# A change to a kernel

A Trainium2 kernel in raw Bass. Each change is traced through the code before it is run; then its result is given, and at the end why.

## The inputs

From the reference program:

~~~python
kernel_name = 'mk_adaln_ffn_d2_seqx_r4_3d198b'
~~~

The reference program's inputs, by name, type and shape:

~~~text
x: float32 [32, 64, 1024]
cond_128: float32 [32, 128]
fside_S_0: float32 [64]
L0_cond_W0: float32 [128, 128]
L0_cond_b0: float32 [128]
L0_cond_W1: float32 [128, 128]
L0_cond_b1: float32 [128]
L0_cond_W2: float32 [128, 8]
L0_cond_b2: float32 [8]
L0_cond_weight: float32 [8, 64, 64, 1]
L0_cond_bias_k: float32 [8, 64]
L0_ffn_weight: float32 [1024, 1024]
L0_ffn_bias: float32 [1024]
L0_ffn_gate_w: float32 [8, 1024]
L0_ffn_in_channel_scale: float32 [8, 1024]
L0_ffn_out_channel_scale: float32 [8, 1024]
L1_cond_weight: float32 [64, 16, 9]
L1_cond_c_weight: float32 [64, 128]
L1_ffn_W: float32 [1024, 1024]
L1_ffn_b: float32 [1024]
L1_ffn_Wq: float32 [256, 1024]
L1_ffn_Wk: float32 [256, 1024]
L1_ffn_A: float32 [8, 16, 1024]
L1_ffn_Bm: float32 [8, 1024, 16]
~~~

## The kernel

This version passes the check below. Parts that the changes do not touch are left out, as marked.

~~~python
from contextlib import ExitStack
import concourse.bass as bass
from concourse import mybir
F32 = mybir.dt.float32
F32R = mybir.dt.float32r
ALU = mybir.AluOpType
ACT = mybir.ActivationFunctionType
AX = mybir.AxisListType
P = 128
B, S, H = 32, 64, 1024
TILES = B * S // P
PAIRS = TILES // 2
L8 = H // P
HALF = 512
E = 8
K8 = 8
R = 16
DK = 32
GROUPS, CG, TAPS = 4, 16, 9
NBG = 2 * GROUPS
NB = P + 1
NQK = 2 * E * DK
# ... lines 23 to 36 stand in the diff
def adaln_ffn_kernel(nc, x, consts, rows, mix, wsign, scales, bias0, toep, wearly, wlate, bm, bias1, out):
    x1_dram = nc.dram_tensor("x1_scratch", (TILES * P, H), F32, kind="Internal").ap()
    rows_dram = nc.dram_tensor("token_rows_scratch", (2, B, S), F32, kind="Internal").ap()
    aggb_row = rows_dram[0:1].rearrange("a b s -> a (b s)")
    ctx_row = rows_dram[1:2].rearrange("a b s -> a (b s)")
    ctx = ExitStack()
    with ctx:
        def sb(name, shape, dt=F32):
            return ctx.enter_context(nc.sbuf_tensor(name, shape, dt))
        def sem(name):
            return ctx.enter_context(nc.semaphore(name))
        def sems(name):
            return [sem(f"{name}{p}") for p in range(2)]
        cst = sb("cst", [P, C_END])
        rws = sb("rws", [64, R_END])
        late = sb("late", [P, 2 * L8 * HALF], F32R)
        early = sb("early", [P, 2, L8, NW], F32R)
        lora = sb("lora", [P, 2, H], F32R)
        band = sb("band", [P, 2 * GROUPS, P])
        late_raw = sb("late_raw", [P, 2, H])
# ... lines 57 to 68 stand in the diff
        routing = sb("routing", [P, P])
# ... lines 70 to 75 stand in the diff
        hid = sb("hid", [P, 2, B])
        att = sb("att", [B, 64])
        att_t = sb("att_t", [K8, B])
# ... lines 79 to 87 stand in the diff
        att_rep = qk[0:K8, :, :].rearrange("k a n -> k (a n)").rearrange("k (b r) -> k b r", b=4)
# ... lines 89 to 101 stand in the diff
        stage_hi = sems("stage_hi")
        stage_lo = sems("stage_lo")
        rows_stored = sem("rows_stored")
        mlp_done = sem("mlp_done")
        mlp_act = sem("mlp_act")
        ctx_done = sem("ctx_done")
# ... lines 108 to 110 left out
        att_t_ready = sem("att_t_ready")
        aggb_done = sem("aggb_done")
        tok_rows_ready = sem("tok_rows_ready")
# ... lines 114 to 117 left out
        first_rows_done = sem("first_rows_done")
        first_rows_ready = sem("first_rows_ready")
# ... lines 120 to 131 stand in the diff
        gate_rcp = sem("gate_rcp")
        routing_ready = sem("routing_ready")
# ... lines 134 to 137 left out
        out_scale_done = sem("out_scale_done")
        u_ready = sem("u_ready")
        u_hi = sem("u_hi")
        u_lo = sem("u_lo")
        ffn0_done = sem("ffn0_done")
        out_scale_ready = sem("out_scale_ready")
        scaled = sem("scaled")
        xb_ready = sem("xb_ready")
        x1_ready = sem("x1_ready")
        x1_stored = sems("x1_stored")
# ... lines 148 to 150 left out
        z_biased = sem("z_biased")
        z_hi = sem("z_hi")
        z_lo = sem("z_lo")
# ... lines 154 to 167 left out
        late_loaded = [sem(f"late_loaded{k}") for k in range(4)]
# ... lines 169 to 175 left out
        def tile_rows(dram, t):
            return dram[bass.ds(t * P, P), :]
        @block.sync
        def _(sp):
            def load_x(i, p):
                sp.dma_start(xs[:, p, :], tile_rows(x, 2 * i + p)).then_inc(x_loaded[p], 16)
            def load_row(row, i, p, loaded):
                src = row[0:1, bass.ds((2 * i + p) * P, P)]
# ... lines 184 to 234 stand in the diff
                half = L8 // 2
                for lo in range(2):
                    for l in range(half):
                        part = (lo * half + l) * CG
                        at = 1 - lo
                        sp.dma_start(raw[part:part + CG, p, :, at:at + P],
                                     src[(1 - lo) * half + l]).then_inc(raw_loaded[p], 16)
# ... lines 242 to 252 stand in the diff
                sp.wait_ge(x1_stored[p], 16 * PAIRS)
                load_resid(0, p)
            def store_out(i, p, both):
                sp.wait_ge(out_ready, both)
                sp.dma_start(tile_rows(out, 2 * i + p), resid[:, p, :]).then_inc(out_stored[p], 16)
            with sp.Fori(0, PAIRS - 1) as i:
                for p in range(2):
                    both = 4 * i + 2 * p + 2
# ... lines 261 to 267 left out
            for h in range(2):
                sp.wait_ge(out_ready, 4 * last + 3 + h)
                cols = slice(h * HALF, (h + 1) * HALF)
                sp.dma_start(tile_rows(out, TILES - 1)[:, cols], resid[:, 1, cols]).then_inc(out_stored[1], 16)
            for p in range(2):
                sp.wait_ge(out_stored[p], 16 * (PAIRS + p))
# ... lines 274 to 317 stand in the diff
                        made = mm(bank[2 + h][:, c * P:(c + 1) * P], scale_w[rows, c * P:(c + 1) * P],
                                  routing_t[rows, :], start=True, stop=True)
                        if c == 3:
                            made.then_inc(in_scale_done, 1)
                    if c < 2:
                        rows = slice(64 + 32 * c, 96 + 32 * c)
                        mm(bank[6 + c][:, :], routing_t[rows, :], scale_w[rows, :], start=True,
                           stop=True).then_inc(out_scale_done, 1)
            def ffn0_step(i, p, k, first_tile=False):
                h, c, a = k // 16, k % 16 // 8 * 4 + k % 4, k % 8 // 4
                if k in (0, 8):
                    pe.wait_ge(u_hi, 4 * i + 2 * p + 1 + k // 8)
                if k in (4, 12):
                    pe.wait_ge(u_lo, 4 * i + 2 * p + 1 + k // 8)
                if k % 16 == 0 and not first_tile:
                    pe.wait_ge(scaled, 4 * i + 2 * p - 1 + h)
                if first_tile and h == 0 and a == 0:
                    pe.wait_ge(signs_ready, c + 1)
                last = mm(bank[4 + h][:, :], parts[:, p, a, c, :], signs[:, c, h * HALF:(h + 1) * HALF],
# ... lines 337 to 369 stand in the diff
                    for s in range(2):
                        last = mm(bank[n // 4][:, (n % 4) * P:(n % 4 + 1) * P], raw[:, p, n, s:s + P],
# ... lines 372 to 437 left out
            pe.wait_ge(out_ready, 4 * last_i)
            period1(last_i, 1, None, None)
# ... lines 440 to 445 stand in the diff
                do(hid[:, k, :], bank[0][:, k * B:(k + 1) * B], ACT.Gelu,
                   bias=cst[:, C_B0 + k:C_B0 + k + 1]).then_inc(mlp_act, 1)
# ... lines 448 to 465 stand in the diff
            def spread_routing(i, p):
                act.wait_ge(gate_rcp, 2 * i + p + 1)
                do(routing[:, :].rearrange("p (a e) -> p a e", e=E),
                   gate[:, 8:16].rearrange("p (a e) -> p a e", a=1).broadcast_to([P, P // E, E]), ACT.Copy,
                   scale=gate[:, 4:5]).then_inc(routing_ready, 1)
# ... lines 471 to 515 stand in the diff
                do(wlate_s[:, 0, 2 * k:2 * k + 2, :].rearrange("p c n -> p (c n)"), late_src[k],
                   ACT.Copy).then_inc(late_hi, 1)
            def period1(i, p, ni, q):
                nq, n0 = NQK // 2, NH - NQK // 2
                act.wait_ge(qk_done, 4 * i + 2 * p + 1)
                do(qk[:, 0, 0:n0], bank[2][:, nq:NH], ACT.Copy).then_inc(k_copied, 1)
                act.wait_ge(qk_done, 4 * i + 2 * p + 2)
                do(qk[:, 0, n0:nq], bank[3][:, 0:nq - n0], ACT.Copy).then_inc(k_copied, 1)
                act.wait_ge(score_max, 4 * i + 2 * p + 2)
# ... lines 525 to 535 stand in the diff
            last = PAIRS - 1
            period1(last, 0, last, 1)
            period1(last, 1, None, None)
        @block.vector
        def _(dve):
# ... lines 541 to 550 stand in the diff
            v.tensor_reduce(att[:, 8:9], att[:, 0:K8], AX.X, ALU.max, negate=True).then_inc(att_step, 1)
            dve.wait_ge(att_exp, 1)
# ... lines 553 to 556 left out
            v.tensor_tensor(att_tiles, att[:, 32:32 + K8].rearrange("b (t k) -> b t k", t=1).broadcast_to([B, TILES, K8]),
                            rws[0:B, R_TILE:R_TILE + P].rearrange("b (t k) -> b t k", t=TILES), ALU.mult).then_inc(att_tiled, 1)
            dve.wait_ge(att_spread, 1)
            v.tensor_copy(att_bc[:, :, :].rearrange("p t k -> p (t k)"), bank[2][:, 0:P]).then_inc(att_bc_ready, 1)
# ... lines 561 to 599 stand in the diff
                v.scalar_tensor_tensor(routing_t[:, :], routing_hi[:, :].bitcast(F32), cst[:, C_RLO:C_RLO + 1],
                                       bank[3][:, 0:P], ALU.mult, ALU.add).then_inc(routing_split, 1)
# ... lines 602 to 614 stand in the diff
                dve.wait_ge(out_scale_ready, 4 * i + 2 * p + h + 1)
                o = os_sb[:, h * HALF:(h + 1) * HALF]
# ... lines 617 to 656 stand in the diff
                dve.wait_ge(late_hi, k + 1)
                cols = slice(2 * k, 2 * k + 2)
                hi, lo = (wlate_s[:, a, cols, :].rearrange("p c n -> p (c n)") for a in range(2))
                v.tensor_tensor(lo, late_src[k], hi.bitcast(F32), ALU.subtract).then_inc(late_lo, 1)
            rest_of_late(1)
            rest_of_late(3)
            def period1(i, p, ni, q):
# ... lines 664 to 680 left out
                if ni is not None:
                    add_context(ni, q, (0,))
                dve.wait_ge(wh_hi, t1)
# ... lines 684 to 692 stand in the diff
                    o = resid[:, p, h * HALF:(h + 1) * HALF]
                    v.tensor_tensor(o, bank[4 + 2 * p + h][:, :], o, ALU.add).then_inc(out_ready, 1)
# ... lines 695 to 697 left out
            period1(last, 0, last, 1)
            period1(last, 1, None, None)
# ... lines 700 to 735 stand in the diff
                g.tensor_tensor(lo, late_src[k], hi.bitcast(F32), ALU.subtract).then_inc(late_lo, 1)
            pool.wait_ge(bias1_loaded, 16)
# ... lines 738 to 746 left out
def lay_out(a):
# ... lines 748 to 752 left out
    turned = lambda w: w.reshape(w.shape[0], P, L8).transpose(1, 2, 0)
    consts = z(P, C_END)
    consts[:, C_W0:C_W0 + P] = f["L0_cond_W0"]
    consts[:, C_W1:C_W1 + P] = f["L0_cond_W1"]
    consts[:, C_W2:C_W2 + K8] = f["L0_cond_W2"]
    consts[:, C_CW:C_CW + S] = f["L1_cond_c_weight"].T
# ... lines 759 to 765 stand in the diff
    rows[0:B, R_FS:R_FS + S] = f["fside_S_0"]
    rows[0:K8, R_BK:R_BK + S] = f["L0_cond_bias_k"]
# ... lines 768 to 776 left out
    wsign = turned(perm(f["L0_ffn_weight"], 0))
# ... lines 778 to 787 left out
    bm = perm(f["L1_ffn_Bm"], 1).transpose(0, 2, 1).reshape(NA, H)
    return dict(x=perm(f["x"], 2).reshape(TILES * P, H), consts=consts, rows=rows, mix=mix, wsign=wsign,
                scales=scales, bias0=perm(f["L0_ffn_bias"], 0)[None], toep=toep, wearly=wearly,
                wlate=w1[:, :, HALF:], bm=bm, bias1=perm(f["L1_ffn_b"], 0)[None])
def kernel(**inputs):
    import numpy as np
    import concourse.bacc as bacc
    from concourse.bass_utils import run_bass_kernel_spmd
    nc = bacc.Bacc("TRN2", target_bir_lowering=False, num_devices=1)
    given = lay_out(inputs)
    arrays, args = {}, []
    for name in _INS:
        a = np.ascontiguousarray(given[name])
        arrays[f"in_{name}"] = a
# ... lines 802 to 807 left out
~~~

## The check

Each version is built for the chip and then run in the instruction-level simulator with its race detector on. The run must end, and the outputs must be finite and agree with the reference within bounds. A version can fail by a data race, a semaphore race, a deadlock, NaN or inf, wrong values, a read of memory that it has not written, or a refusal by the build. The simulator fills memory that was never written with NaN and refuses most reads of bytes that still belong to an earlier tile. The race detector takes semaphore waits and drains, with what follows from them, as order. Queue order serves between TensorE's matmuls and transposes, except in the row-tile case below; on another engine it does not order a compute instruction's write after an earlier compute instruction's read, whatever the distance. It also counts as data races, when nothing orders them, two engines on one PSUM bank and 32-partition quadrant, reads included; two matmuls from different row tiles of one tiling mode into one bank and quadrant; and two Pool instructions in which different Q7 cores both read or both write the same 16 partitions, the cores being counted from each operand's start partition. A wait on an engine's compute instruction covers its earlier compute instructions. Most reads of SBUF or PSUM bytes last written under another tensor's name are refused, padding included.

## Change 1, to the kernel above

~~~diff
--- before.py
+++ after.py
@@ -23,14 +23,15 @@
 NA = E * R
 NH = (NQK + NA) // 2
 NW = 2 * NH + HALF
-C_W0, C_W1, C_W2 = 0, 128, 256
-C_CW, C_CT, C_B0, C_B1 = 264, 328, 360, 361
-C_GATE, C_ID = 362, 426
-C_RLO, C_SLO, C_SSG = 554, 555, 556
-C_END = 557
+EP = 32
+C_W0, C_CT, C_B0, C_B1 = 0, 128, 160, 161
+C_W1, C_W2, C_CW = 162, 290, 298
+C_GATE, C_ID, C_SEL = 362, 618, 746
+C_RLO, C_SLO, C_SSG = 754, 755, 756
+C_END = 757
 PRODUCTS = ((0, 0), (0, 1), (1, 0))
-LOGITS_AT, TURN_AT, SCALES_AT, CONV0_AT = 12, 20, 26, 8
-SIGNS_FIRST = 6
+TURN_AT, BLOCK_AT, SUM_AT, CONV0_AT = 7, 18, 26, 8
+SIGNS_FIRST = 4
 LORA_AT = 11
 R_B2, R_FS, R_BK = 0, 8, 72
 R_HALF, R_TILE, R_END = 136, 264, 392
@@ -57,12 +58,13 @@
         stage = sb("stage", [P, 2, NW])
         scale_w = sb("scale_w", [P, HALF], F32R)
         parts = sb("parts", [P, 2, 2, L8, P], F32R)
-        work = sb("work", [P, 4, H])
+        y_t = sb("y_t", [P, 2, L8, P])
+        work = sb("work", [P, 3, H])
         xs = sb("xs", [P, 2, H])
         raw = sb("raw", [P, 2, NBG, NB])
         mix_w = sb("mix_w", [P, S, K8])
         weighted = sb("weighted", [P, S, K8])
-        agg = sb("agg", [P, 2, P])
+        agg = sb("agg", [P, 2, S])
         att_bc = sb("att_bc", [P, TILES, K8])
         bias_bc = sb("bias_bc", [P, H])
         row_bc = sb("row_bc", [P, 2, P])
@@ -70,6 +72,7 @@
         routing_hi = sb("routing_hi", [P, P], F32R)
         routing_t = sb("routing_t", [P, P], F32R)
         gate = sb("gate", [P, 64])
+        logits_t = sb("logits_t", [P, P])
         qk = sb("qk", [P, 2, NQK // 2])
         wh = sb("wh", [P, NA])
         wh_t = sb("wh_t", [P, 2, P], F32R)
@@ -79,9 +82,9 @@
         tok_rows = sb("tok_rows", [B, 2, S])
         signs = late[:, :].rearrange("p (c n) -> p c n", c=L8)
         wlate_s = late[:, :].rearrange("p (a c n) -> p a c n", a=2, c=L8)
-        y_t = work[:, 0, :].rearrange("p (c t) -> p c t", c=L8)
-        os_sb = work[:, 1, :]
-        resid = work[:, 2:4, :]
+        z_t = y_t[:, 0, :, :]
+        os_sb = work[:, 0, :]
+        resid = work[:, 1:3, :]
         sign_src = [stage[:, 0, 0:H], stage[:, 1, 0:H], late_raw[:, 0, :], late_raw[:, 1, :], os_sb,
                     band[:, :, :].rearrange("p a n -> p (a n)"), resid[:, 0, :], resid[:, 1, :]]
         att_tiles = wh[0:B, :].rearrange("b (t k) -> b t k", t=TILES)
@@ -89,13 +92,14 @@
         late_src = [late_raw[:, 0, :], late_raw[:, 1, :], stage[:, 1, 0:H], xs[:, 0, :]]
         ident = cst[:, C_ID:C_ID + P]
         bank = [ctx.enter_context(nc.psum_tensor(f"bank{k}", [P, HALF], F32)) for k in range(8)]
-        consts_loaded = sem("consts_loaded")
+        consts_loaded = [sem(f"consts_loaded{k}") for k in range(3)]
         rows_loaded = sem("rows_loaded")
         mix_loaded = sem("mix_loaded")
         scales_loaded = sem("scales_loaded")
         bias0_loaded = sem("bias0_loaded")
         bias1_loaded = sem("bias1_loaded")
         x_loaded = sems("x_loaded")
+        x_again_loaded = sems("x_again_loaded")
         aggb_loaded = sems("aggb_loaded")
         ctx_loaded = sems("ctx_loaded")
         stage_loaded = sems("stage_loaded")
@@ -120,12 +124,13 @@
         sign_loaded = [sem(f"sign_loaded{c}") for c in range(L8)]
         signs_ready = sem("signs_ready")
         agg_weighted = sem("agg_weighted")
-        agg_zeroed = sem("agg_zeroed")
         agg_ready = sem("agg_ready")
         scale_hi = sem("scale_hi")
         scale_ready = sem("scale_ready")
         y_done = sem("y_done")
         y_biased = sem("y_biased")
+        logits_made = sem("logits_made")
+        logits_copied = sem("logits_copied")
         logits_done = sem("logits_done")
         gate_max = sem("gate_max")
         gate_exp = sem("gate_exp")
@@ -184,51 +189,76 @@
                 sp.dma_start(row_bc[:, p, :], src.broadcast_to([P, P])).then_inc(loaded[p], 16)
             def load_stage(p, src, n):
                 sp.dma_start(stage[:, p, 0:n], src).then_inc(stage_loaded[p], 16)
-            sp.dma_start(cst[:, :], consts).then_inc(consts_loaded, 16)
+            def load_consts(k, lo, hi):
+                sp.dma_start(cst[:, lo:hi], consts[:, lo:hi]).then_inc(consts_loaded[k], 16)
+            def load_sign(c):
+                sp.dma_start(sign_src[c], wsign[:, c, :]).then_inc(sign_loaded[c], 16)
+            load_consts(0, C_W0, C_W1)
             sp.dma_start(rws[:, :], rows).then_inc(rows_loaded, 16)
+            load_consts(2, C_GATE, C_END)
             load_x(0, 0)
+            for c in range(3):
+                load_sign(c)
             sp.dma_start(bias_bc[:, 0:HALF], scales).then_inc(scales_loaded, 16)
+            load_sign(3)
             load_x(0, 1)
-            for c in range(L8):
-                sp.dma_start(sign_src[c], wsign[:, c, :]).then_inc(sign_loaded[c], 16)
+            for c in range(4, L8):
+                load_sign(c)
+            sp.wait_ge(tok_rows_ready, 2)
+            sp.dma_start(rows_dram.rearrange("a b s -> b a s"), tok_rows[:, :, :]).then_inc(rows_stored, 16)
+            def load_next(i, p, biased):
+                sp.wait_ge(y_biased, biased)
+                load_x(i, p)
+                load_row(aggb_row, i, p, aggb_loaded)
+            def load_again(i, p):
+                sp.dma_start(resid[:, p, :], tile_rows(x, 2 * i + p)).then_inc(x_again_loaded[p], 16)
+            sp.wait_ge(rows_stored, 16)
+            load_next(1, 0, 2)
+            for p in range(2):
+                sp.wait_ge(signs_ready, 7 + p)
+                load_again(0, p)
             sp.wait_ge(scale_ready, 1)
             sp.dma_start(bias_bc[:, :], bias0.broadcast_to([P, H])).then_inc(bias0_loaded, 16)
-            sp.wait_ge(tok_rows_ready, 2)
-            sp.dma_start(rows_dram.rearrange("a b s -> b a s"), tok_rows[:, :, :]).then_inc(rows_stored, 16)
+            load_next(1, 1, 4)
             late_pairs = wlate.rearrange("q (k c) n -> k q (c n)", c=2)
-            sp.wait_ge(signs_ready, 1)
+            load_stage(1, bm, H)
             load_stage(0, wearly[:, 0, :], NW)
-            sp.wait_ge(signs_ready, 2)
-            load_stage(1, bm, H)
+            load_next(2, 0, 6)
             for k in range(2):
-                sp.wait_ge(signs_ready, 3 + k)
                 sp.dma_start(late_raw[:, k, :], late_pairs[k]).then_inc(late_loaded[k], 16)
-            sp.wait_ge(signs_ready, 6)
             sp.dma_start(band[:, :, :].rearrange("p a n -> p (a n)"), toep).then_inc(band_loaded, 16)
-            sp.wait_ge(rows_stored, 16)
-            def store_x1(i, p, both):
-                sp.wait_ge(x1_ready, both)
+            def store_x1(i, p):
+                sp.wait_ge(x1_ready, 4 * i + 2 * p + 2)
                 sp.dma_start(tile_rows(x1_dram, 2 * i + p), resid[:, p, :]).then_inc(x1_stored[p], 16)
-            def load_next(i, p, both):
-                sp.wait_ge(xb_ready, both)
-                sp.wait_ge(y_biased, both)
-                load_x(i + 1, p)
-                load_row(aggb_row, i + 1, p, aggb_loaded)
-            with sp.Fori(0, PAIRS - 1) as i:
-                load_next(i, 0, 4 * i + 2)
-                store_x1(i, 0, 4 * i + 2)
-                load_next(i, 1, 4 * i + 4)
+            def replace_x1(i, p):
+                store_x1(i, p)
+                sp.wait_ge(x1_stored[p], 16 * (i + 1))
+                load_again(i + 1, p)
+            def next_chunk(i):
                 sp.wait_ge(stage_hi[0], i + 1)
                 sp.wait_ge(stage_lo[0], i + 1)
                 load_stage(0, wearly[:, bass.ds(i + 1, 1), :].rearrange("p a n -> p (a n)"), NW)
-                store_x1(i, 1, 4 * i + 4)
+            with sp.Fori(0, PAIRS - 3) as i:
+                load_next(i + 2, 1, 4 * i + 8)
+                replace_x1(i, 0)
+                next_chunk(i)
+                load_next(i + 3, 0, 4 * i + 10)
+                replace_x1(i, 1)
+            late_i, last = PAIRS - 3, PAIRS - 1
+            load_next(last, 1, 4 * late_i + 8)
+            replace_x1(late_i, 0)
+            next_chunk(late_i)
+            replace_x1(late_i, 1)
             sp.wait_ge(stage_hi[1], 1)
             sp.wait_ge(stage_lo[1], 1)
             sp.dma_start(stage[:, 1, 0:H], late_pairs[2]).then_inc(late_loaded[2], 16)
-            last = PAIRS - 1
+            sp.wait_ge(y_done, 2 * TILES - 2)
+            sp.dma_start(xs[:, 0, :], late_pairs[3]).then_inc(late_loaded[3], 16)
             for p in range(2):
                 sp.wait_ge(y_biased, 4 * last + 2 * p + 2)
                 load_row(ctx_row, 0, p, ctx_loaded)
+            replace_x1(last - 1, 0)
+            next_chunk(last - 1)
             def load_raw(i, p):
                 sp.wait_ge(x1_stored[p], 16 * (i + 1))
                 src = tile_rows(x1_dram, 2 * i + p).rearrange("(n c) (l q) -> l c n q", c=CG, l=L8)
@@ -242,11 +272,11 @@
             sp.wait_ge(pads_zeroed, 2)
             load_raw(0, 0)
             load_raw(0, 1)
+            replace_x1(last - 1, 1)
             sp.wait_ge(xb_ready, 2 * TILES)
             sp.dma_start(bias_bc[:, :], bias1.broadcast_to([P, H])).then_inc(bias1_loaded, 16)
-            sp.dma_start(xs[:, 0, :], late_pairs[3]).then_inc(late_loaded[3], 16)
-            store_x1(last, 0, 4 * last + 2)
-            store_x1(last, 1, 4 * last + 4)
+            store_x1(last, 0)
+            store_x1(last, 1)
             def load_resid(i, p):
                 sp.dma_start(resid[:, p, :], tile_rows(x1_dram, 2 * i + p)).then_inc(resid_loaded[p], 16)
             for p in range(2):
@@ -274,44 +304,63 @@
         @block.tensor
         def _(pe):
             mm = nc.tensor.matmul
-            pe.wait_ge(consts_loaded, 16)
+            pe.wait_ge(consts_loaded[0], 16)
             mm(bank[0][:, 0:B], cst[:, C_W0:C_W0 + P], cst[:, C_CT:C_CT + B], start=True, stop=True).then_inc(mlp_done, 1)
-            mm(bank[1][0:B, 0:S], cst[:, C_CT:C_CT + B], cst[:, C_CW:C_CW + S], start=True, stop=True).then_inc(ctx_done, 1)
+            pe.wait_ge(consts_loaded[1], 16)
             pe.wait_ge(mlp_act, 1)
             mm(bank[0][:, B:2 * B], cst[:, C_W1:C_W1 + P], hid[:, 0, :], start=True, stop=True).then_inc(mlp_done, 1)
             pe.wait_ge(mlp_act, 2)
             mm(bank[2][0:B, 0:K8], hid[:, 1, :], cst[:, C_W2:C_W2 + K8], start=True, stop=True).then_inc(mlp_done, 1)
+            mm(bank[7][0:B, 0:S], cst[:, C_CT:C_CT + B], cst[:, C_CW:C_CW + S], start=True, stop=True).then_inc(ctx_done, 1)
+            pe.wait_ge(consts_loaded[2], 16)
             pe.wait_ge(att_tiled, 1)
             mm(bank[2][:, 0:P], rws[0:B, R_HALF:R_HALF + P], wh[0:B, :], start=True, stop=True).then_inc(att_spread, 1)
             nc.tensor.transpose(bank[3][0:K8, 0:B], att[:, 32:32 + K8], ident[0:B, 0:B]).then_inc(att_turned, 1)
             bias_k = rws[0:K8, R_BK:R_BK + S]
+            pe.wait_ge(att_t_ready, 1)
+            mm(bank[5][0:B, 0:S], att_t[:, :], bias_k, start=True, stop=True).then_inc(aggb_done, 1)
             pe.wait_ge(att_rep_ready, 1)
             for b in range(4):
                 last = mm(bank[4][:, b * S:(b + 1) * S], att_rep[:, b, :], bias_k, start=True, stop=True)
             last.then_inc(first_rows_done, 1)
-            pe.wait_ge(att_t_ready, 1)
-            mm(bank[5][0:B, 0:S], att_t[:, :], bias_k, start=True, stop=True).then_inc(aggb_done, 1)
-            def product_y(i, p):
+            def product_y(i, p, first_tile=False):
                 pe.wait_ge(x_loaded[p], 16 * (i + 1))
-                pe.wait_ge(agg_ready, 4 * i + 2 * p + 2)
-                for h in range(2):
-                    for c in range(4):
-                        at = (4 * h + c) * P
-                        last = mm(bank[h][:, c * P:(c + 1) * P], xs[:, p, at:at + P],
-                                  agg[:, p, :], start=True, stop=True)
-                    last.then_inc(y_done, 1)
-            def product_logits(i, p):
+                pe.wait_ge(agg_ready, 2 * i + p + 1)
+                if not first_tile:
+                    pe.wait_ge(y_biased, 4 * i + 2 * p)
                 for c in range(L8):
-                    if c % 4 == 0:
-                        pe.wait_ge(y_biased, 4 * i + 2 * p + 1 + c // 4)
-                    last = mm(bank[2][:, 0:E], y_t[:, c, :], cst[:, C_GATE + c * E:C_GATE + (c + 1) * E],
-                              start=(c == 0), stop=(c == L8 - 1))
-                last.then_inc(logits_done, 1)
-            def turn_routing(i, p):
+                    for b in range(2):
+                        for g in range(2):
+                            at = c * P + g * S
+                            rows = slice(b * S, (b + 1) * S)
+                            made = mm(bank[b][g * S:(g + 1) * S, c * S:(c + 1) * S], xs[rows, p, at:at + S],
+                                      agg[rows, p, :], start=True, stop=True)
+                        if c == L8 - 1:
+                            made.then_inc(y_done, 1)
+            def product_logits(i, p, first_tile=False):
+                pe.wait_ge(y_biased, 4 * i + 2 * p + 2)
+                if not first_tile:
+                    pe.wait_ge(gate_exp, 2 * i + p)
+                for c in range(L8):
+                    at = slice(EP * (c % 4), EP * (c % 4) + EP)
+                    made = mm(bank[2][at, 0:P], cst[:, C_GATE + c * EP:C_GATE + (c + 1) * EP], y_t[:, p, c, :],
+                              start=(c < 4), stop=(c >= 4))
+                made.then_inc(logits_made, 1)
+            def sum_logits(i, p, first_tile=False):
+                pe.wait_ge(logits_copied, 2 * i + p + 1)
+                if not first_tile:
+                    pe.wait_ge(u_ready, 4 * i + 2 * p - 1)
+                mm(bank[2][:, 0:E], logits_t[:, :], cst[:, C_SEL:C_SEL + E], start=True, stop=True).then_inc(logits_done, 1)
+            def turn_routing(i, p, first_tile=False):
                 pe.wait_ge(routing_ready, 2 * i + p + 1)
+                if not first_tile:
+                    pe.wait_ge(u_ready, 4 * i + 2 * p)
                 nc.tensor.transpose(bank[3][:, 0:P], routing[:, :], ident).then_inc(routing_turned, 1)
-            def product_scales(i, p):
+            def product_scales(i, p, first_tile=False, copied=1):
                 pe.wait_ge(routing_split, 2 * i + p + 1)
+                pe.wait_ge(logits_copied, 2 * i + p + copied)
+                if not first_tile:
+                    pe.wait_ge(out_scale_ready, 4 * i + 2 * p)
                 for c in range(4):
                     for h in range(2):
                         rows = slice(32 * h, 32 * h + 32)
@@ -337,33 +386,50 @@
                           start=(k % 16 == 0), stop=(k % 16 == 15))
                 if k % 16 == 15:
                     last.then_inc(ffn0_done, 1)
-            product_y(0, 0)
-            product_logits(0, 0)
+            product_y(0, 0, True)
+            product_logits(0, 0, True)
             product_y(0, 1)
+            sum_logits(0, 0, True)
+            turn_routing(0, 0, True)
             pe.wait_ge(scale_ready, 1)
-            turn_routing(0, 0)
-            product_scales(0, 0)
-            def period0(i, p, ni, q, first_tile=False):
-                if not first_tile:
-                    pe.wait_ge(y_biased, 4 * i + 2 * p + 2)
-                    product_y(ni, q)
+            product_scales(0, 0, True)
+            def period0(i, p, one, two=None, three=None):
                 for k in range(32):
-                    if k == LOGITS_AT:
-                        pe.wait_ge(u_ready, 4 * i + 2 * p + 2)
-                        product_logits(ni, q)
                     if k == TURN_AT:
-                        turn_routing(ni, q)
-                    if k == SCALES_AT:
-                        pe.wait_ge(out_scale_ready, 4 * i + 2 * p + 2)
-                        product_scales(ni, q)
-                    ffn0_step(i, p, k, first_tile)
-            period0(0, 0, 0, 1, True)
-            period0(0, 1, 1, 0)
-            with pe.Fori(1, PAIRS - 1) as i:
-                period0(i, 0, i, 1)
-                period0(i, 1, i + 1, 0)
+                        turn_routing(*one)
+                    if k == BLOCK_AT:
+                        if two:
+                            product_logits(*two)
+                        if three:
+                            product_y(*three)
+                        product_scales(*one, copied=2 if two else 1)
+                    if k == SUM_AT and two:
+                        sum_logits(*two)
+                    ffn0_step(i, p, k)
+            for k in range(32):
+                if k == 6:
+                    pe.wait_ge(u_ready, 1)
+                    product_logits(0, 1)
+                if k == 10:
+                    sum_logits(0, 1)
+                    product_y(1, 0)
+                if k == 16:
+                    turn_routing(0, 1)
+                if k == 22:
+                    product_logits(1, 0)
+                    product_y(1, 1)
+                    product_scales(0, 1, copied=2)
+                if k == 28:
+                    sum_logits(1, 0)
+                ffn0_step(0, 0, k, True)
+            period0(0, 1, (1, 0), (1, 1), (2, 0))
+            with pe.Fori(1, PAIRS - 2) as i:
+                period0(i, 0, (i, 1), (i + 1, 0), (i + 1, 1))
+                period0(i, 1, (i + 1, 0), (i + 1, 1), (i + 2, 0))
             last_i = PAIRS - 1
-            period0(last_i, 0, last_i, 1)
+            period0(last_i - 1, 0, (last_i - 1, 1), (last_i, 0), (last_i, 1))
+            period0(last_i - 1, 1, (last_i, 0), (last_i, 1))
+            period0(last_i, 0, (last_i, 1))
             def product_conv(i, p):
                 pe.wait_ge(raw_loaded[p], (i + 1) * (16 * L8))
                 for n in range(NBG):
@@ -440,6 +506,7 @@
         @block.scalar
         def _(act):
             do = nc.scalar.activation
+            act.dma_start(cst[:, C_W1:C_GATE], consts[:, C_W1:C_GATE]).then_inc(consts_loaded[1], 16)
             act.dma_start(mix_w[:, :, :], mix).then_inc(mix_loaded, 16)
             for k in range(2):
                 act.wait_ge(mlp_done, k + 1)
@@ -448,18 +515,22 @@
             act.wait_ge(att_step, 2)
             do(att[:, 16:16 + K8], att[:, 0:K8], ACT.Exp, bias=att[:, 8:9], accum_out=att[:, 9:10]).then_inc(att_exp, 1)
             act.wait_ge(att_turned, 1)
+            do(att_t[:, :], bank[3][0:K8, 0:B], ACT.Copy).then_inc(att_t_ready, 1)
             do(att_rep[:, :, :], bank[3][0:K8, 0:4].rearrange("k (b a) -> k b a", a=1).broadcast_to([K8, 4, P]),
                ACT.Copy).then_inc(att_rep_ready, 1)
-            do(att_t[:, :], bank[3][0:K8, 0:B], ACT.Copy).then_inc(att_t_ready, 1)
             act.wait_ge(first_rows_done, 1)
             do(row_bc[:, :, :].rearrange("p a n -> p (a n)"), bank[4][:, 0:2 * P], ACT.Copy).then_inc(first_rows_ready, 1)
-            act.wait_ge(scales_loaded, 16)
-            do(scale_w[:, :], bias_bc[:, 0:HALF], ACT.Copy, scale=cst[:, C_SSG:C_SSG + 1]).then_inc(scale_hi, 1)
             def take_signs(c):
                 act.wait_ge(sign_loaded[c], 16)
                 do(signs[:, c, :], sign_src[c], ACT.Sign).then_inc(signs_ready, 1)
-            for c in range(SIGNS_FIRST):
+            for c in range(SIGNS_FIRST - 1):
                 take_signs(c)
+            act.wait_ge(scales_loaded, 16)
+            do(scale_w[:, :], bias_bc[:, 0:HALF], ACT.Copy, scale=cst[:, C_SSG:C_SSG + 1]).then_inc(scale_hi, 1)
+            take_signs(SIGNS_FIRST - 1)
+            def copy_logits(i, p):
+                act.wait_ge(logits_made, 2 * i + p + 1)
+                do(logits_t[:, :], bank[2][:, 0:P], ACT.Copy).then_inc(logits_copied, 1)
             def gate_exps(i, p):
                 act.wait_ge(gate_max, 2 * i + p + 1)
                 do(gate[:, 8:16], bank[2][:, 0:E], ACT.Exp, bias=gate[:, 0:1], accum_out=gate[:, 1:2]).then_inc(gate_exp, 1)
@@ -471,45 +542,71 @@
             def round_routing(i, p):
                 act.wait_ge(routing_turned, 2 * i + p + 1)
                 do(routing_hi[:, :], bank[3][:, 0:P], ACT.Copy).then_inc(routing_rounded, 1)
-            def round_parts(i, p, ready, done, cols, halves=(0, 1)):
+            def round_parts(i, p, src, ready, done, cols, halves=(0, 1)):
                 for h in halves:
                     act.wait_ge(ready, 4 * i + 2 * p + h + 1)
-                    do(cols(parts[:, p, 0], h), cols(y_t, h), ACT.Copy).then_inc(done, 1)
+                    do(cols(parts[:, p, 0], h), cols(src, h), ACT.Copy).then_inc(done, 1)
             by_block = lambda a, h: a[:, 4 * h:4 * h + 4, :]
             by_token = lambda a, h: a[:, :, 64 * h:64 * h + 64]
-            def copy_out_scale(i, p, reused):
-                for h in range(2):
-                    act.wait_ge(out_scale_done, 4 * i + 2 * p + h + 1)
-                    if reused:
-                        act.wait_ge(x1_ready, 4 * i + 2 * p - 1 + h)
-                    do(os_sb[:, h * HALF:(h + 1) * HALF], bank[6 + h][:, :], ACT.Copy).then_inc(out_scale_ready, 1)
+            def copy_out_scale(i, p, h, reused=True):
+                act.wait_ge(out_scale_done, 4 * i + 2 * p + h + 1)
+                if reused:
+                    act.wait_ge(x1_ready, 4 * i + 2 * p - 1 + h)
+                do(os_sb[:, h * HALF:(h + 1) * HALF], bank[6 + h][:, :], ACT.Copy).then_inc(out_scale_ready, 1)
             def round_stage(p, n, loaded, dst):
                 act.wait_ge(stage_loaded[p], loaded)
                 do(dst, stage[:, p, 0:n], ACT.Copy).then_inc(stage_hi[p], 1)
-            def tile0(i, p, reused=True, fresh=False):
-                gate_exps(i, p)
-                spread_routing(i, p)
-                if not reused:
-                    take_signs(SIGNS_FIRST)
-                round_routing(i, p)
-                if not reused:
-                    for c in range(SIGNS_FIRST + 1, L8):
-                        take_signs(c)
-                    act.wait_ge(signs_ready, L8)
+            def round_u(i, p, fresh=False):
                 if not fresh:
                     act.wait_ge(ffn0_done, 4 * i + 2 * p - 2)
-                round_parts(i, p, u_ready, u_hi, by_block)
-                copy_out_scale(i, p, reused)
-            tile0(0, 0, False, True)
+                round_parts(i, p, y_t[:, p], u_ready, u_hi, by_block)
+            copy_logits(0, 0)
+            take_signs(SIGNS_FIRST)
+            gate_exps(0, 0)
+            spread_routing(0, 0)
+            take_signs(SIGNS_FIRST + 1)
+            round_routing(0, 0)
+            take_signs(SIGNS_FIRST + 2)
+            act.wait_ge(signs_ready, SIGNS_FIRST + 3)
+            round_u(0, 0, True)
+            take_signs(SIGNS_FIRST + 3)
+            copy_out_scale(0, 0, 0, False)
+            copy_out_scale(0, 0, 1, False)
+            copy_logits(0, 1)
+            gate_exps(0, 1)
+            spread_routing(0, 1)
+            act.wait_ge(signs_ready, L8)
+            round_routing(0, 1)
+            copy_logits(1, 0)
+            round_u(0, 1, True)
+            gate_exps(1, 0)
+            spread_routing(1, 0)
+            copy_out_scale(0, 1, 0)
             round_stage(1, H, 16, lora[:, 0, :])
-            tile0(0, 1, True, True)
-            with act.Fori(0, PAIRS - 1) as i:
-                round_stage(0, NW, (i + 1) * 16, early[:, 0, bass.ds(i, 1), :].rearrange("p a n -> p (a n)"))
-                tile0(i + 1, 0)
-                tile0(i + 1, 1)
-            round_stage(0, NW, 16 * L8, early[:, 0, L8 - 1, :])
+            def period0(i, p, one, two=None, chunk=None):
+                if one:
+                    round_routing(*one)
+                copy_out_scale(i, p, 1)
+                if chunk is not None:
+                    round_stage(0, NW, (chunk + 1) * 16, early[:, 0, bass.ds(chunk, 1), :].rearrange("p a n -> p (a n)"))
+                if two:
+                    copy_logits(*two)
+                if one:
+                    round_u(*one)
+                if two:
+                    gate_exps(*two)
+                    spread_routing(*two)
+                if one:
+                    copy_out_scale(*one, 0)
+            period0(0, 1, (1, 0), (1, 1), 0)
+            with act.Fori(1, PAIRS - 1) as i:
+                period0(i, 0, (i, 1), (i + 1, 0))
+                period0(i, 1, (i + 1, 0), (i + 1, 1), i)
+            last = PAIRS - 1
+            period0(last, 0, (last, 1))
+            period0(last, 1, None, None, last)
             act.wait_ge(ffn0_done, 2 * TILES - 2)
-            round_parts(0, 0, z_biased, z_hi, by_token)
+            round_parts(0, 0, z_t, z_biased, z_hi, by_token)
             act.wait_ge(ffn0_done, 2 * TILES)
             for k in range(4):
                 act.wait_ge(late_loaded[k], 16)
@@ -525,11 +622,11 @@
                 do(gate[:, 16:24], gate[:, 24:32], ACT.Exp, bias=gate[:, 2:3], scale=float(DK) ** -0.5,
                    accum_out=gate[:, 3:4]).then_inc(score_exp, 1)
                 if ni is not None:
-                    round_parts(ni, q, z_biased, z_hi, by_token, (0,))
+                    round_parts(ni, q, z_t, z_biased, z_hi, by_token, (0,))
                 act.wait_ge(wh_turned, 2 * i + p + 1)
                 do(wh_t[:, 0, :], bank[3][:, NH:NH + P], ACT.Copy).then_inc(wh_hi, 1)
                 if ni is not None:
-                    round_parts(ni, q, z_biased, z_hi, by_token, (1,))
+                    round_parts(ni, q, z_t, z_biased, z_hi, by_token, (1,))
             with act.Fori(0, PAIRS - 1) as i:
                 period1(i, 0, i, 1)
                 period1(i, 1, i + 1, 0)
@@ -541,10 +638,7 @@
             v = nc.vector
             v.memset(raw[0:64, :, :, 0:1], 0.0).then_inc(pads_zeroed, 1)
             v.memset(raw[64:128, :, :, P:NB], 0.0).then_inc(pads_zeroed, 1)
-            v.memset(agg[:, :, :], 0.0).then_inc(agg_zeroed, 1)
             dve.wait_ge(rows_loaded, 16)
-            dve.wait_ge(ctx_done, 1)
-            v.tensor_tensor(tok_rows[:, 1, :], bank[1][0:B, 0:S], rws[0:B, R_FS:R_FS + S], ALU.add).then_inc(tok_rows_ready, 1)
             dve.wait_ge(mlp_done, 3)
             v.tensor_tensor(att[:, 0:K8], bank[2][0:B, 0:K8], rws[0:B, R_B2:R_B2 + K8], ALU.add).then_inc(att_step, 1)
             dve.wait_ge(att_step, 1)
@@ -561,39 +655,34 @@
             def mix_kernels(i, p, first_tile=False):
                 t = 2 * i + p
                 if not first_tile:
-                    dve.wait_ge(agg_ready, 2 * t)
+                    dve.wait_ge(agg_ready, t)
                 v.tensor_tensor(weighted[:, :, :], mix_w[:, :, :], att_bc[:, bass.ds(t, 1), :].broadcast_to([P, S, K8]),
                                 ALU.mult).then_inc(agg_weighted, 1)
                 dve.wait_ge(agg_weighted, t + 1)
-                for h in range(2):
-                    rows = slice(h * S, (h + 1) * S)
-                    v.tensor_reduce(agg[rows, p, rows], weighted[rows, :, :], AX.X, ALU.add).then_inc(agg_ready, 1)
+                v.tensor_reduce(agg[:, p, :], weighted[:, :, :], AX.X, ALU.add).then_inc(agg_ready, 1)
             dve.wait_ge(mix_loaded, 16)
             dve.wait_ge(att_bc_ready, 1)
-            dve.wait_ge(agg_zeroed, 1)
             mix_kernels(0, 0, True)
-            mix_kernels(0, 1)
+            dve.wait_ge(ctx_done, 1)
+            v.tensor_tensor(tok_rows[:, 1, :], bank[7][0:B, 0:S], rws[0:B, R_FS:R_FS + S], ALU.add).then_inc(tok_rows_ready, 1)
             dve.wait_ge(aggb_done, 1)
             v.tensor_copy(tok_rows[:, 0, :], bank[5][0:B, 0:S]).then_inc(tok_rows_ready, 1)
-            dve.wait_ge(scale_hi, 1)
-            v.scalar_tensor_tensor(scale_w[:, :], bias_bc[:, 0:HALF], cst[:, C_SLO:C_SLO + 1], scale_w[:, :].bitcast(F32),
-                                   ALU.mult, ALU.add).then_inc(scale_ready, 1)
-            def add_mix_bias(i, p, first_tile=False, first_rows=False):
-                if first_rows:
+            def add_mix_bias(i, p, first_tiles=False):
+                if first_tiles:
                     dve.wait_ge(first_rows_ready, 1)
                 else:
                     dve.wait_ge(aggb_loaded[p], 16 * i)
-                if not first_tile:
-                    dve.wait_ge(u_lo, 4 * i + 2 * p)
-                for h in range(2):
-                    dve.wait_ge(y_done, 4 * i + 2 * p + h + 1)
-                    v.tensor_tensor(y_t[:, 4 * h:4 * h + 4, :], bank[h][:, :].rearrange("p (c t) -> p c t", c=4),
-                                    row_bc[:, p:p + 1, :].broadcast_to([P, 4, P]), ALU.add).then_inc(y_biased, 1)
-            def route(i, p):
-                t1 = 2 * i + p + 1
-                dve.wait_ge(logits_done, t1)
+                    dve.wait_ge(u_lo, 4 * i + 2 * p - 2)
+                for b in range(2):
+                    dve.wait_ge(y_done, 4 * i + 2 * p + b + 1)
+                    tokens = slice(b * S, (b + 1) * S)
+                    v.tensor_tensor(y_t[:, p, :, tokens], bank[b][:, :].rearrange("p (c t) -> p c t", c=L8),
+                                    row_bc[:, p:p + 1, tokens].broadcast_to([P, L8, S]), ALU.add).then_inc(y_biased, 1)
+            def route_max(i, p):
+                dve.wait_ge(logits_done, 2 * i + p + 1)
                 v.tensor_reduce(gate[:, 0:1], bank[2][:, 0:E], AX.X, ALU.max, negate=True).then_inc(gate_max, 1)
-                dve.wait_ge(gate_exp, t1)
+            def route_sum(i, p):
+                dve.wait_ge(gate_exp, 2 * i + p + 1)
                 v.reciprocal(gate[:, 4:5], gate[:, 1:2]).then_inc(gate_rcp, 1)
             def split_routing(i, p):
                 dve.wait_ge(routing_rounded, 2 * i + p + 1)
@@ -602,13 +691,13 @@
             def scale_in(i, p):
                 for h in range(2):
                     dve.wait_ge(in_scale_done, 4 * i + 2 * p + h + 1)
-                    y_h = y_t[:, 4 * h:4 * h + 4, :]
+                    y_h = y_t[:, p, 4 * h:4 * h + 4, :]
                     v.tensor_tensor(y_h, bank[2 + h][:, :].rearrange("p (c t) -> p c t", c=4), y_h,
                                     ALU.mult).then_inc(u_ready, 1)
-            def take_rest(i, p, rounded, done, cols, halves=(0, 1)):
+            def take_rest(i, p, src, rounded, done, cols, halves=(0, 1)):
                 for h in halves:
                     dve.wait_ge(rounded, 4 * i + 2 * p + h + 1)
-                    v.tensor_tensor(cols(parts[:, p, 1], h), cols(y_t, h), cols(parts[:, p, 0], h).bitcast(F32),
+                    v.tensor_tensor(cols(parts[:, p, 1], h), cols(src, h), cols(parts[:, p, 0], h).bitcast(F32),
                                     ALU.subtract).then_inc(done, 1)
             def scale_out(i, p, h):
                 dve.wait_ge(ffn0_done, 4 * i + 2 * p + h + 1)
@@ -617,40 +706,70 @@
                 v.tensor_tensor(o, bank[4 + h][:, :], o, ALU.mult).then_inc(scaled, 1)
             by_block = lambda a, h: a[:, 4 * h:4 * h + 4, :]
             by_token = lambda a, h: a[:, :, 64 * h:64 * h + 64]
-            def period0(i, p, ni, q, mix_next=True, first=False):
-                add_mix_bias(ni, q, first_rows=first)
-                if mix_next:
-                    mix_kernels(i + 1, p)
-                route(ni, q)
-                split_routing(ni, q)
-                scale_out(i, p, 0)
-                scale_in(ni, q)
-                take_rest(ni, q, u_hi, u_lo, by_block)
-                scale_out(i, p, 1)
-            add_mix_bias(0, 0, True, first_rows=True)
-            route(0, 0)
+            def rest_of_u(i, p, h):
+                take_rest(i, p, y_t[:, p], u_hi, u_lo, by_block, (h,))
+            add_mix_bias(0, 0, True)
+            dve.wait_ge(scale_hi, 1)
+            v.scalar_tensor_tensor(scale_w[:, :], bias_bc[:, 0:HALF], cst[:, C_SLO:C_SLO + 1], scale_w[:, :].bitcast(F32),
+                                   ALU.mult, ALU.add).then_inc(scale_ready, 1)
+            mix_kernels(0, 1)
+            route_max(0, 0)
+            route_sum(0, 0)
             split_routing(0, 0)
             scale_in(0, 0)
-            take_rest(0, 0, u_hi, u_lo, by_block)
-            period0(0, 0, 0, 1, first=True)
-            period0(0, 1, 1, 0)
-            with dve.Fori(1, PAIRS - 1) as i:
-                period0(i, 0, i, 1)
-                period0(i, 1, i + 1, 0)
+            rest_of_u(0, 0, 0)
+            add_mix_bias(0, 1, True)
+            rest_of_u(0, 0, 1)
+            mix_kernels(1, 0)
+            route_max(0, 1)
+            route_sum(0, 1)
+            mix_kernels(1, 1)
+            add_mix_bias(1, 0)
+            split_routing(0, 1)
+            scale_out(0, 0, 0)
+            scale_in(0, 1)
+            rest_of_u(0, 1, 0)
+            route_max(1, 0)
+            rest_of_u(0, 1, 1)
+            route_sum(1, 0)
+            add_mix_bias(1, 1)
+            mix_kernels(2, 0)
+            def period0(i, p, before, one, two=None, three=None, four=None):
+                scale_out(*before, 1)
+                split_routing(*one)
+                if four:
+                    mix_kernels(*four)
+                scale_out(i, p, 0)
+                scale_in(*one)
+                rest_of_u(*one, 0)
+                if two:
+                    route_max(*two)
+                rest_of_u(*one, 1)
+                if two:
+                    route_sum(*two)
+                if three:
+                    add_mix_bias(*three)
+            period0(0, 1, (0, 0), (1, 0), (1, 1), (2, 0), (2, 1))
+            with dve.Fori(1, PAIRS - 2) as i:
+                period0(i, 0, (i - 1, 1), (i, 1), (i + 1, 0), (i + 1, 1), (i + 2, 0))
+                period0(i, 1, (i, 0), (i + 1, 0), (i + 1, 1), (i + 2, 0), (i + 2, 1))
             last = PAIRS - 1
-            period0(last, 0, last, 1, False)
+            period0(last - 1, 0, (last - 2, 1), (last - 1, 1), (last, 0), (last, 1))
+            period0(last - 1, 1, (last - 1, 0), (last, 0), (last, 1))
+            period0(last, 0, (last - 1, 1), (last, 1))
+            scale_out(last, 0, 1)
             def add_context(i, p, halves=(0, 1)):
                 dve.wait_ge(ctx_loaded[p], 16 * (i + 1))
                 dve.wait_ge(z_lo, 4 * i + 2 * p)
                 for h in halves:
                     dve.wait_ge(conv_done, 4 * i + 2 * p + h + 1)
-                    zt = y_t[:, :, 64 * h:64 * h + 64].rearrange("p l (n c) -> p n l c", c=CG)
+                    zt = z_t[:, :, 64 * h:64 * h + 64].rearrange("p l (n c) -> p n l c", c=CG)
                     add = row_bc[:, p:p + 1, 64 * h:64 * h + 64].rearrange("p l (n c) -> p n l c", c=CG)
                     v.tensor_tensor(zt, bank[h][:, :].rearrange("p (n l c) -> p n l c", n=4, l=L8),
                                     add.broadcast_to([P, 4, L8, CG]), ALU.add).then_inc(z_biased, 1)
             dve.wait_ge(u_lo, 2 * TILES)
             add_context(0, 0)
-            take_rest(0, 0, z_hi, z_lo, by_token)
+            take_rest(0, 0, z_t, z_hi, z_lo, by_token)
             scale_out(last, 1, 0)
             scale_out(last, 1, 1)
             def rest_of_late(k):
@@ -684,9 +803,9 @@
                 v.tensor_tensor(wh_t[:, 1, :], bank[3][:, NH:NH + P], wh_t[:, 0, :].bitcast(F32),
                                 ALU.subtract).then_inc(wh_lo, 1)
                 if ni is not None:
-                    take_rest(ni, q, z_hi, z_lo, by_token, (0,))
+                    take_rest(ni, q, z_t, z_hi, z_lo, by_token, (0,))
                     add_context(ni, q, (1,))
-                    take_rest(ni, q, z_hi, z_lo, by_token, (1,))
+                    take_rest(ni, q, z_t, z_hi, z_lo, by_token, (1,))
                 dve.wait_ge(resid_ready, t1)
                 for h in range(2):
                     dve.wait_ge(ffn1_done, 4 * i + 2 * p + h + 1)
@@ -700,36 +819,35 @@
         @block.gpsimd
         def _(pool):
             g = nc.gpsimd
-            def add_bias0(i, p, first_tiles=False):
-                pool.wait_ge(x_loaded[p], 16 * (i + 1))
-                if not first_tiles:
-                    pool.wait_ge(x1_stored[p], 16 * i)
-                g.tensor_tensor(resid[:, p, :], xs[:, p, :], bias_bc[:, :], ALU.add).then_inc(xb_ready, 2)
-            def make_x1(i, p):
+            def add_bias0(i, p):
+                pool.wait_ge(x_again_loaded[p], 16 * (i + 1))
+                g.tensor_tensor(resid[:, p, :], resid[:, p, :], bias_bc[:, :], ALU.add).then_inc(xb_ready, 2)
+            def make_x1(i, p, h):
                 pool.wait_ge(xb_ready, 4 * i + 2 * p + 2)
-                for h in range(2):
-                    pool.wait_ge(scaled, 4 * i + 2 * p + h + 1)
-                    cols = slice(h * HALF, (h + 1) * HALF)
-                    g.tensor_tensor(resid[:, p, cols], os_sb[:, cols], resid[:, p, cols], ALU.add).then_inc(x1_ready, 1)
+                pool.wait_ge(scaled, 4 * i + 2 * p + h + 1)
+                cols = slice(h * HALF, (h + 1) * HALF)
+                g.tensor_tensor(resid[:, p, cols], os_sb[:, cols], resid[:, p, cols], ALU.add).then_inc(x1_ready, 1)
             def rest_of_stage(p, n, rounded, dst, hi):
                 pool.wait_ge(stage_hi[p], rounded)
                 g.tensor_tensor(dst, stage[:, p, 0:n], hi.bitcast(F32), ALU.subtract).then_inc(stage_lo[p], 1)
-            pool.wait_ge(signs_ready, L8)
+            pool.wait_ge(u_lo, 2)
             pool.wait_ge(bias0_loaded, 16)
-            add_bias0(0, 0, True)
-            add_bias0(0, 1, True)
+            add_bias0(0, 0)
+            def period0(i, p, one, chunk=None):
+                make_x1(i, p, 0)
+                if one:
+                    add_bias0(*one)
+                if chunk is not None:
+                    hi, lo = (early[:, a, bass.ds(chunk, 1), :].rearrange("p a n -> p (a n)") for a in range(2))
+                    rest_of_stage(0, NW, chunk + 1, lo, hi)
+                make_x1(i, p, 1)
+            period0(0, 0, (0, 1))
             rest_of_stage(1, H, 1, lora[:, 1, :], lora[:, 0, :])
             with pool.Fori(0, PAIRS - 1) as i:
-                make_x1(i, 0)
-                chunk = [early[:, a, bass.ds(i, 1), :].rearrange("p a n -> p (a n)") for a in range(2)]
-                rest_of_stage(0, NW, i + 1, chunk[1], chunk[0])
-                add_bias0(i + 1, 0)
-                make_x1(i, 1)
-                add_bias0(i + 1, 1)
+                period0(i, 1, (i + 1, 0), i)
+                period0(i + 1, 0, (i + 1, 1))
             last = PAIRS - 1
-            make_x1(last, 0)
-            rest_of_stage(0, NW, L8, early[:, 1, L8 - 1, :], early[:, 0, L8 - 1, :])
-            make_x1(last, 1)
+            period0(last, 1, None, last)
             for k in (0, 2):
                 pool.wait_ge(late_hi, k + 1)
                 hi, lo = (wlate_s[:, a, 2 * k:2 * k + 2, :].rearrange("p c n -> p (c n)") for a in range(2))
@@ -759,7 +877,8 @@
     consts[:, C_CT:C_CT + B] = f["cond_128"].T
     consts[:, C_B0] = f["L0_cond_b0"]
     consts[:, C_B1] = f["L0_cond_b1"]
-    consts[:, C_GATE:C_GATE + L8 * E] = turned(f["L0_ffn_gate_w"]).reshape(P, L8 * E)
+    consts[:, C_GATE:C_ID].reshape(P, L8, EP)[:, :, 0:E] = turned(f["L0_ffn_gate_w"])
+    consts[:, C_SEL:C_SEL + E] = np.arange(P)[:, None] % EP == np.arange(E)[None]
     consts[:, C_ID:C_ID + P] = np.eye(P, dtype=np.float32)
     rows = z(64, R_END)
     rows[0:B, R_B2:R_B2 + K8] = f["L0_cond_b2"]
~~~

### Trace

1. The diff, hunk by hunk.
   - Constants: columns are re-laid out, `EP = 32`, new `C_SEL`, and `C_END` goes 557 to 757.
   - Buffers: new `y_t` [P,2,8,128] and `logits_t` [P,128]; `work` goes from 4 to 3 rows; `agg` goes to [P,2,64]; `z_t`, `os_sb` and `resid` are re-aliased.
   - Semaphores: three `consts_loaded`, plus `x_again_loaded`, `logits_made` and `logits_copied`; `agg_zeroed` goes.
   - SP: new load order, `load_again` and `replace_x1`.
   - PE: 64-row `product_y` in banks 0/1, `product_logits` in quadrants of bank 2, `sum_logits`, a new period.
   - ACT, DVE, Pool: a pipeline one tile deeper. Host: padded gate columns and a selector.

2. Constants. `load_consts(0, C_W0, C_W1)` brings columns 0..161 (W0, CT, B0, B1). ACT's DMA brings 162..361 (W1, W2, CW). `load_consts(2, C_GATE, C_END)` brings 362..756. PE waits on each before use. Is `C_SSG` ready when ACT scales `scale_w`? ACT has passed `att_turned`, whose transpose follows `pe.wait_ge(consts_loaded[2], 16)`. The gate region is 8*32 = 256 columns, 362..617, and splitting its last axis stays a view in numpy, so the assignment lands.

3. `product_y`. Do different row tiles meet in one bank? Rows 0..63 go to bank 0 and rows 64..127 to bank 1, with g choosing output partitions 0..63 or 64..127. Each bank sees one row tile. Every output is start and stop in one, so clearing written bits in a bank loses no partial sum. Each bank's last matmul (c=7, g=1) increments `y_done`, and matmuls complete in program order by the Trainium skill's TensorE page. `y_biased` >= 2t guards reuse of the banks.

4. Bank 2. For t=0, `logits_made`=1, ACT copies (`logits_copied`=1), then `sum_logits` overwrites the bank. In a middle period t, `product_logits(t+2)` waits `gate_exp` t+2, the exp of tile t+1. `product_scales(t+1)` waits `logits_copied` t+3, the copy of tile t+2. `sum_logits(t+2)` waits `u_ready` 2(t+2)-1 = 2t+3, the bank-2 half of `scale_in(t+1)`. Bank 3's transpose of tile t+1 waits `u_ready` 2t+2. All readers are covered.

5. `y_t` and `parts`. `add_mix_bias(t)` waits `u_lo` 2t-2, so tile t-2 has left that half. `round_u(t)` waits `ffn0_done` 2t-2. `agg` has no direct wait on PE: is `mix_kernels(t+4)` racing `product_y(t+2)`? In `period0(0,1)`, `four=(2,1)` writes `agg[:,1]`, while `add_mix_bias(1,1)` already waited for that tile's `y_done` on DVE. In the loop, tile 6 follows tile 4's bias in the same way. Closed.

6. Sign sources. `os_sb` holds sign 4 and is rewritten by `copy_out_scale(0,0,0,False)`; ACT waits `signs_ready` 7 beforehand. `resid[:,0]` and `resid[:,1]` hold signs 6 and 7, and `load_again(0,p)` waits 7+p. Stage, band and late loads come after those waits.

7. Can the first trips lock? PE at k=6 needs `y_biased` 4. DVE gives it after `rest_of_u(0,0,0)`, which needs `u_hi` 1, which needs `signs_ready` 7, which no later PE step holds. At k=10 `logits_copied` 2 follows `copy_out_scale(0,0,1)`. At k=22 `y_biased` 6 needs `mix_kernels(1,1)` and the row loaded by `load_next(1,0,2)`. Tile 1 at k=16 needs `scaled` 2, the first step of DVE's first full period. None is circular.

8. A middle and the last trip of the `resid` loop. Pool at tile 2i runs `add_bias0` for tile 2i+1, which needs `replace_x1(i-1,1)`. SP reaches that after `y_biased` 4i+6, met at the end of period 2i-1. Pool at tile 2i+1 needs `replace_x1(i,0)`, after `y_biased` 4i+8, met in period 2i. At the end SP waits `y_done` 30, covering tile 14, before overwriting `xs[:,0]`; tile 15's load was issued earlier. No cycle is found.

9. Space, bytes per partition; a tensor with fewer partitions still reserves its bytes on all 128.
   - cst 3028, rws 1568: 4596.
   - late 32768: 37364. early 2*8*1152*4 = 73728: 111092.
   - lora 8192, band 4096, late_raw 8192: 131572.
   - stage 9216, scale_w 2048, parts 16384: 159220.
   - y_t 8192, work 12288, xs 8192: 187892.
   - raw 8256, mix_w 2048, weighted 2048: 200244.
   - agg 512, att_bc 512, bias_bc 4096, row_bc 1024: 206388.
   - routing, routing_hi, routing_t 1536; gate 256; logits_t 512: 208692.
   - qk 2048, wh 512, wh_t 1024: 212276.
   - hid 256, att 256, att_t 128, tok_rows 512: 213428.

   The old kernel differs by 800 + 8192 - 4096 - 512 + 512 = 4896, giving 208532.

10. Against the limit. The Trainium skill's SBUF page gives 224 KiB active per partition, less 16 KiB of descriptor scratch: 229376 - 16384 = 212992. The old 208532 fits with 4460 to spare, which agrees with its passing. The new 213428 is 436 over, before any alignment. The doubled `y_t` and the 200 extra constant columns outgrow what `work` gave back. Does the page's "about 208 KiB" leave room? Only if the scratch is not reserved in full, and the printed `Bacc` call passes no argument that reduces it.

11. Weighing. The pipeline's waits close wherever traced; the riskiest runtime access, `agg` rewritten without a direct PE wait, is closed by `y_done` in `add_mix_bias`. The one fault found is the allocation overrun, met before anything runs. The forecast is a build refusal for space, with a pass remaining possible should the usable size be slightly larger than stated.

Verdict before the run: the build refuses it (chance of passing: 32 in 100).

### Result

The version was refused by the build.

~~~text
AssertionError: ran out of SBUF while allocating tensor att_t (dt.float32[8, 32]); need 128B, have 32B (base=229312, top=229344)
  line 923, in kernel: adaln_ffn_kernel(nc, *args, out)
  line 81, in adaln_ffn_kernel: att_t = sb("att_t", [K8, B])
  line 46, in sb: return ctx.enter_context(nc.sbuf_tensor(name, shape, dt))
~~~

## Trying a fix

Steps 9 and 10 found this overrun. `att_t` needs 128 bytes with 32 between base 229312 and top 229344, and `tok_rows` would need 512 more: 608 short. The setup-only pair can lie inside `raw`, idle apart from its pads until `load_raw`.

~~~diff
--- before.py
+++ after.py
@@ -79,6 +79,6 @@
         hid = sb("hid", [P, 2, B])
         att = sb("att", [B, 64])
-        att_t = sb("att_t", [K8, B])
-        tok_rows = sb("tok_rows", [B, 2, S])
+        att_t = raw[0:K8, 0, 2, 1:1 + B]
+        tok_rows = raw[0:B, 0, 0:2, 1:1 + S]
         signs = late[:, :].rearrange("p (c n) -> p c n", c=L8)
         wlate_s = late[:, :].rearrange("p (a c n) -> p a c n", a=2, c=L8)
~~~

The two tensors that did not fit need no bytes now, and everything before them fitted with 32 to spare. Their columns miss the zeroed pad column 0 and each other. PE reads `att_t` before `aggb_done`, DVE follows with `tok_rows_ready`, and SP waits for `rows_stored` before any `load_raw`, so reuse is ordered. The remaining risk is a fault in the long pipeline rewrite, which the build refusal kept from running. Chance of passing: 73 in 100.

The patched version passed the check.

The run confirms that the two views into `raw` cure the fault: the allocation fits, and the new pipeline passes the check unaltered. It was not run on a chip. No wait is added and no overlap given up, since `load_raw` already came after `rows_stored`. The cost is that `raw` holds setup data for a while, and only 32 bytes stay free. `hid`, which the printed lines use only in setup, could move into `raw` likewise if more room were needed.

## Why change 1 failed

The deciding rule is that all SBUF tensors that a kernel holds at once must fit in a partition together with the DMA descriptor scratch, whose 16 KiB come from the Trainium skill's SBUF page; the exact top comes from the build. Before the change the same tensors were 4896 bytes smaller, which left slack enough for the small ones allocated last. The room returned by `work` and `agg` did not pay for `y_t`, `logits_t` and the wider `cst`.

On a chip. The build refuses this version, so no program exists and nothing reaches a chip.

The trace in hindsight. The forecast was right, and steps 9 and 10 decided it. The real overrun is larger than the "436 over" of step 10: the top lies 32 bytes below 229376, and the base 140 bytes above the sum of the tensors before `att_t` plus scratch, which with the 436 make 608. The "4460 to spare" of step 10 is too large for the same reason. The step allowed for alignment; rounding `cst` up to a multiple of 32 explains 12 of the 140, and the message itemises none of them. The result also settles the doubt whether the scratch is reserved in full.

The refusal alone said nothing of the waits in steps 3 to 8. The patched version leaves those waits as they were and passes, so the check found no race and no deadlock in them, which agrees with those steps. The 32 in 100 left for a pass rested on a slightly larger usable size, and the size was slightly smaller.

To carry over. When a change adds or doubles SBUF tensors in a kernel already near the limit, sum every tensor's bytes per partition and add the DMA scratch, small tensors included, before tracing any semaphore.
